# A change to a kernel

A Trainium2 kernel in Tile for eight cores. Each change is traced through the code before it is run; then its result is given, and at the end why.

## The inputs

From the reference program:

~~~python
kernel_name = 'mk_seq_preln_d1_jaxref_r8_7a6895'
_drawn_inputs = setup_float32
def setup_float32(seed: int=0):
    np.random.seed(seed)
    _w = jnp.asarray
    def _L0_attn_setup():
        import jax, jax.numpy as jnp
        import numpy as np
        HEAD_SIZE = 64
        key = jax.random.key(0)
        ks = jax.random.split(key, 5)
        B, N, D, H, E, O = (2, 256, 128, 16, HEAD_SIZE, 128)
        return {'query': jax.random.normal(ks[0], (B, N, D), dtype=jnp.float32), 'Wq': jax.random.normal(ks[1], (H, D, E), dtype=jnp.float32) / np.sqrt(D), 'Wk': jax.random.normal(ks[2], (H, D, E), dtype=jnp.float32) / np.sqrt(D), 'Wv': jax.random.normal(ks[3], (H, D, E), dtype=jnp.float32) / np.sqrt(D), 'Wp': jax.random.normal(ks[4], (H * E, O), dtype=jnp.float32) / np.sqrt(H * E), 'bp': jnp.zeros((O,), dtype=jnp.float32)}
    _L0_attn_in = _L0_attn_setup()
    def _L0_ffn_setup():
        import jax, jax.numpy as jnp
        import numpy as np
        EPS = 1e-06
        N_EXPERTS = 8
        def _rms_norm(x, scale, eps=EPS):
            mean_sq = jnp.mean(x.astype(jnp.float32) ** 2, axis=-1, keepdims=True)
            s = scale.astype(jnp.float32) * jax.lax.rsqrt(mean_sq + eps)
            return x * s.astype(x.dtype)
        def _dist2(x, y):
            nx = jnp.sum(x ** 2, axis=-1)[..., :, None]
            ny = jnp.sum(y ** 2, axis=-1)[..., None, :]
            return nx + ny - 2.0 * (x @ y.T)
        key = jax.random.key(0)
        ks = jax.random.split(key, 5)
        dim, hidden, E = (128, 256, N_EXPERTS)
        x = jax.random.normal(ks[0], (4, 256, dim), dtype=jnp.float32)
        scale = jnp.ones((dim,), dtype=jnp.float32)
        centroids = jax.random.normal(ks[1], (E, dim), dtype=jnp.float32)
        up_w = jax.random.normal(ks[2], (E, dim, hidden * 2), dtype=jnp.float32) * dim ** (-0.5)
        down_w = jax.random.normal(ks[3], (E, hidden, dim), dtype=jnp.float32) * hidden ** (-0.5)
        return {'x': x, 'scale': scale, 'centroids': centroids, 'up_w': up_w, 'down_w': down_w}
    _L0_ffn_in = _L0_ffn_setup()
    _d = {'L0_attn_query': _L0_attn_in['query'], 'L0_attn_Wq': _L0_attn_in['Wq'], 'L0_attn_Wk': _L0_attn_in['Wk'], 'L0_attn_Wv': _L0_attn_in['Wv'], 'L0_attn_Wp': _L0_attn_in['Wp'], 'L0_attn_bp': _L0_attn_in['bp'], 'L0_ffn_scale': _L0_ffn_in['scale'], 'L0_ffn_centroids': _L0_ffn_in['centroids'], 'L0_ffn_up_w': _L0_ffn_in['up_w'], 'L0_ffn_down_w': _L0_ffn_in['down_w']}
    _x0 = _d['L0_attn_query']
    _d['L0_attn_query'] = jax.random.normal(jax.random.fold_in(jax.random.key(0), 1), (8, 512, 128), dtype=_x0.dtype)
    del _x0
    return _d
def setup_float32(seed=0):
    import zlib
    import numpy as np
    out = dict(_drawn_inputs(seed))
    spreads = {'L0_attn_bp': (0.0, 0.1), 'L0_ffn_scale': (1.0, 0.2)}
    factors = {}
    for name, (base, spread) in spreads.items():
        noise = np.random.default_rng([zlib.crc32(name.encode()), seed]).standard_normal(out[name].shape)
        drawn = base * np.exp(spread * noise) if base else spread * noise
        out[name] = jnp.asarray(drawn.astype(out[name].dtype))
    for name, factor in factors.items():
        out[name] = (out[name] * factor).astype(out[name].dtype)
    return out
def setup_inputs():
    return {k: jnp.asarray(v).astype(jnp.bfloat16) for k, v in setup_float32(0).items()}
~~~

## The kernel

This version passes the check below.

~~~python
import numpy as np
import concourse.bass as bass
import concourse.tile as tile
from concourse import mybir
from concourse.masks import make_identity
from concourse.kernels.custom_comms.mesh import tile_mesh_allgather_device
F32 = mybir.dt.float32
BF16 = mybir.dt.bfloat16
U32 = mybir.dt.uint32
ALU = mybir.AluOpType
ACT = mybir.ActivationFunctionType
AX = mybir.AxisListType
PSUM = bass.MemoryType.PSUM
def input_shard_spec():
    return {"L0_attn_query": (("core_a", "core_b", "hbm"), None, None)}
def kernel(tc, ins, outs):
    nc = tc.nc
    x_d = ins["L0_attn_query"]
    out = outs[0]
    N, D, H, E, NE, HID = 512, 128, 16, 64, 8, 256
    NC = N // 128
    with (
        tc.tile_pool(name="const", bufs=1) as cp,
        tc.tile_pool(name="work", bufs=3) as wp,
        tc.tile_pool(name="ps_s", bufs=2, space=PSUM) as ps_s,
        tc.tile_pool(name="ps_o", bufs=2, space=PSUM) as ps_o,
        tc.tile_pool(name="ps_m", bufs=2, space=PSUM) as ps_m,
    ):
        ident = cp.tile([128, 128], BF16, name="ident")
        make_identity(nc, ident[:])
        identf = cp.tile([128, 128], F32, name="identf")
        make_identity(nc, identf[:])
        x_sb = cp.tile([128, NC, D], BF16, name="x_sb")
        nc.sync.dma_start(out=x_sb[:], in_=x_d[0].rearrange("(c p) d -> p c d", p=128))
        wq = cp.tile([128, H, E], BF16, name="wq")
        wk = cp.tile([128, H, E], BF16, name="wk")
        wv = cp.tile([128, H, E], BF16, name="wv")
        nc.scalar.dma_start(out=wq[:], in_=ins["L0_attn_Wq"].rearrange("h d e -> d h e"))
        nc.sync.dma_start(out=wk[:], in_=ins["L0_attn_Wk"].rearrange("h d e -> d h e"))
        nc.gpsimd.dma_start(out=wv[:], in_=ins["L0_attn_Wv"].rearrange("h d e -> d h e"))
        wpj = cp.tile([128, 8, 128], BF16, name="wpj")
        wp_v = ins["L0_attn_Wp"].rearrange("(e c hl) o -> hl e c o", e=E, hl=2)
        for hl in range(2):
            nc.sync.dma_start(out=wpj[hl * 64:(hl + 1) * 64], in_=wp_v[hl])
        bp = cp.tile([128, 128], BF16, name="bp")
        nc.sync.dma_start(out=bp[:], in_=ins["L0_attn_bp"][:].unsqueeze(0).to_broadcast([128, 128]))
        scl = cp.tile([128, 1], BF16, name="scl")
        nc.sync.dma_start(out=scl[:], in_=ins["L0_ffn_scale"][:].unsqueeze(1))
        cen = cp.tile([NE, 128], BF16, name="cen")
        nc.sync.dma_start(out=cen[:], in_=ins["L0_ffn_centroids"][:, :])
        upw = cp.tile([128, NE, 2 * HID], BF16, name="upw")
        nc.gpsimd.dma_start(out=upw[:], in_=ins["L0_ffn_up_w"].rearrange("e d h -> d e h"))
        dnw = cp.tile([128, NE, 2, 128], BF16, name="dnw")
        nc.gpsimd.dma_start(out=dnw[:], in_=ins["L0_ffn_down_w"].rearrange("e (k p) d -> p e k d", p=128))
        mhalf = cp.tile([128, 8], F32, name="mhalf")
        nc.gpsimd.memset(mhalf[:], -0.5)
        iota8 = cp.tile([128, 8], F32, name="iota8")
        nc.gpsimd.iota(iota8[:], pattern=[[1, 8]], base=0, channel_multiplier=0,
                       allow_small_or_imprecise_dtypes=True)
        xf = cp.tile([128, NC, D], F32, name="xf")
        mv = cp.tile([128, NC, 2], F32, name="mv")
        rstd = cp.tile([128, NC], F32, name="rstd")
        for c in range(NC):
            st = wp.tile([128, 6], F32, name="st")
            nc.vector.bn_stats(st[:], x_sb[:, c, :])
            nc.vector.bn_aggr(mv[:, c, :], st[:])
        ve = cp.tile([128, NC], F32, name="ve")
        nc.vector.tensor_scalar(ve[:], mv[:, :, 1], 1e-5, None, ALU.add)
        nc.gpsimd.tensor_tensor(rstd[:], ve[:], mhalf[:, 0:NC], ALU.pow)
        xn = cp.tile([128, NC, D], BF16, name="xn")
        for c in range(NC):
            nc.vector.tensor_scalar(xn[:, c, :], x_sb[:, c, :], mv[:, c, 0:1], rstd[:, c:c + 1],
                                    ALU.subtract, ALU.mult)
        xnT = cp.tile([128, N], BF16, name="xnT")
        pt = ps_m.tile([128, N], BF16, name="m")
        for c in range(NC):
            nc.tensor.transpose(pt[:, c * 128:(c + 1) * 128], xn[:, c, :], ident[:])
        nc.vector.tensor_copy(xnT[:], pt[:])
        xb = cp.tile([128, NC, D], F32, name="xb")
        for c in range(NC):
            nc.gpsimd.tensor_tensor(xb[:, c, :], x_sb[:, c, :], bp[:], ALU.add)
        cT = cp.tile([128, NE], F32, name="cT")
        cenf = cp.tile([NE, 128], F32, name="cenf")
        nc.vector.tensor_copy(cenf[:], cen[:])
        pc = ps_m.tile([128, 512], F32, name="m")
        nc.tensor.transpose(pc[:, 0:NE], cenf[:], identf[0:NE, 0:NE])
        sclf = cp.tile([128, 1], F32, name="sclf")
        nc.vector.tensor_copy(sclf[:], scl[:])
        nc.vector.tensor_scalar(cT[:], pc[:, 0:NE], sclf[:], 2.0, ALU.mult, ALU.mult)
        c2 = cp.tile([128, NE], F32, name="c2")
        nc.scalar.activation(c2[:], pc[:, 0:NE], ACT.Square)
        negones = cp.tile([128, 128], F32, name="negones")
        nc.gpsimd.memset(negones[:], -1.0)
        vv = cp.tile([128, NC, H, E + 1], BF16, name="vv")
        nc.gpsimd.memset(vv[:, :, :, E:E + 1], 1.0)
        wvf = wv[:].rearrange("p h e -> p (h e)")
        for c in range(NC):
            for g in range(2):
                pv = ps_m.tile([128, 512], F32, name="m")
                nc.tensor.matmul(pv[:], xnT[:, c * 128:(c + 1) * 128], wvf[:, g * 512:(g + 1) * 512],
                                 start=True, stop=True)
                nc.vector.tensor_copy(vv[:, c, g * 8:(g + 1) * 8, 0:E],
                                      pv[:].rearrange("p (h e) -> p h e", e=E))
        qT = cp.tile([128, 8, N], BF16, name="qT")
        kT = cp.tile([128, 8, N], BF16, name="kT")
        for p in range(8):
            for (w, dst) in ((wq, qT), (wk, kT)):
                pq = ps_m.tile([128, 512], F32, name="m")
                nc.tensor.matmul(pq[:], w[:, 2 * p:2 * p + 2, :].rearrange("p h e -> p (h e)"), xnT[:],
                                 start=True, stop=True)
                nc.vector.tensor_copy(dst[:, p, :], pq[:])
        res = cp.tile([128, NC, D], BF16, name="res")
        for half in range(2):
            q0 = half * 256
            on = wp.tile([128, 2, H, E], BF16, name="on", bufs=2)
            for p in range(8):
                pp = wp.tile([128, 2, 2, 2, 256], BF16, name="pp")
                for u in range(2):
                    s = ps_s.tile([128, 2, 2, 256], F32, name="s")
                    for mm in range(2):
                        m0 = (u * 2 + mm) * 128
                        for hl in range(2):
                            r = slice(hl * 64, hl * 64 + 64)
                            nc.tensor.matmul(s[:, hl, mm, :], kT[r, p, m0:m0 + 128],
                                             qT[r, p, q0:q0 + 256], start=True, stop=True)
                    nc.scalar.activation(pp[:, u], s[:], ACT.Exp, scale=0.125)
                o = ps_o.tile([128, 2, 2, E + 1], F32, name="o")
                for c in range(2):
                    for hl in range(2):
                        for m in range(4):
                            nc.tensor.matmul(o[:, c, hl, :], pp[:, m // 2, hl, m % 2, c * 128:(c + 1) * 128],
                                             vv[:, m, 2 * p + hl, :], start=(m == 0), stop=(m == 3))
                rc = wp.tile([128, 2, 2, 1], F32, name="rc")
                nc.vector.reciprocal(rc[:], o[:, :, :, E:E + 1])
                nc.vector.tensor_tensor(on[:, :, 2 * p:2 * p + 2, :], o[:, :, :, 0:E],
                                        rc[:].to_broadcast([128, 2, 2, E]), ALU.mult)
            for c in range(2):
                ci = half * 2 + c
                oT = wp.tile([128, 8, 128], BF16, name="oT")
                for g in range(2):
                    po = ps_m.tile([128, 4, 128], BF16, name="m")
                    for j in range(4):
                        k = g * 4 + j
                        nc.tensor.transpose(po[:, j, :], on[:, c, 2 * k:2 * k + 2, :].rearrange("p h e -> p (h e)"),
                                            ident[:])
                    nc.vector.tensor_copy(oT[:, g * 4:(g + 1) * 4, :], po[:])
                px = ps_m.tile([128, 512], F32, name="m")
                for k in range(8):
                    nc.tensor.matmul(px[:, 0:128], oT[:, k, :], wpj[:, k, :], start=(k == 0), stop=(k == 7))
                x1 = wp.tile([128, 128], F32, name="x1")
                nc.vector.tensor_tensor(x1[:], px[:, 0:128], xb[:, ci, :], ALU.add)
                st = wp.tile([128, 6], F32, name="st")
                mv2 = wp.tile([128, 2], F32, name="mv2")
                nc.vector.bn_stats(st[:], x1[:])
                nc.vector.bn_aggr(mv2[:], st[:])
                t2 = wp.tile([128, 2], F32, name="t2")
                nc.vector.tensor_scalar(t2[:, 0:1], mv2[:, 1:2], 1e-5, None, ALU.add)
                nc.vector.tensor_scalar(t2[:, 1:2], mv2[:, 1:2], 1.0 + 1e-6, 1e-11, ALU.mult, ALU.add)
                r2 = wp.tile([128, 2], F32, name="r2")
                nc.gpsimd.tensor_tensor(r2[:], t2[:], mhalf[:, 0:2], ALU.pow)
                xs = wp.tile([128, 128], F32, name="xs")
                nc.vector.tensor_scalar(xs[:], x1[:], mv2[:, 0:1], r2[:, 0:1], ALU.subtract, ALU.mult)
                xh = wp.tile([128, 128], F32, name="xh")
                nc.vector.tensor_scalar(xh[:], x1[:], mv2[:, 0:1], r2[:, 1:2], ALU.subtract, ALU.mult)
                ph = ps_m.tile([128, 512], F32, name="m")
                nc.tensor.transpose(ph[:, 0:128], xh[:], identf[:])
                xhTf = wp.tile([128, 128], F32, name="xhTf")
                nc.vector.tensor_copy(xhTf[:], ph[:, 0:128])
                xhT = wp.tile([128, 128], BF16, name="xhT")
                nc.vector.tensor_scalar(xhT[:], ph[:, 0:128], sclf[:], None, ALU.mult)
                pr = ps_m.tile([128, 512], F32, name="m")
                nc.tensor.matmul(pr[:, 0:NE], xhTf[:], cT[:], start=True, stop=False)
                nc.tensor.matmul(pr[:, 0:NE], negones[:], c2[:], start=False, stop=True)
                sc = wp.tile([128, 8], F32, name="sc")
                nc.vector.tensor_copy(sc[:], pr[:, 0:NE])
                mx = wp.tile([128, 8], F32, name="mx")
                nc.vector.max(mx[:], sc[:])
                ix = wp.tile([128, 8], U32, name="ix")
                nc.vector.max_index(ix[:], mx[:], sc[:])
                ixf = wp.tile([128, 1], F32, name="ixf")
                nc.vector.tensor_copy(ixf[:], ix[:, 0:1])
                oh = wp.tile([128, 8], F32, name="oh")
                nc.vector.tensor_scalar(oh[:], iota8[:], ixf[:], None, ALU.is_equal)
                acc = wp.tile([128, 128], F32, name="acc")
                nc.vector.tensor_tensor(acc[:], x1[:], xs[:], ALU.add)
                for e in range(NE):
                    pu = ps_m.tile([128, 4, 128], F32, name="m")
                    for j in range(4):
                        nc.tensor.matmul(pu[:, j, :], upw[:, e, j * 128:(j + 1) * 128], xhT[:],
                                         start=True, stop=True)
                    tg = wp.tile([128, 2, 128], BF16, name="tg")
                    nc.scalar.activation(tg[:], pu[:, 2:4, :], ACT.Tanh, scale=0.5)
                    hg = wp.tile([128, 2, 128], BF16, name="hg")
                    nc.vector.scalar_tensor_tensor(hg[:], tg[:], 1.0, pu[:, 2:4, :], ALU.add, ALU.mult)
                    hh = wp.tile([128, 2, 128], BF16, name="hh")
                    nc.vector.scalar_tensor_tensor(hh[:], hg[:], 0.5, pu[:, 0:2, :], ALU.mult, ALU.mult)
                    py = ps_m.tile([128, 512], F32, name="m")
                    for k in range(2):
                        nc.tensor.matmul(py[:, 0:128], hh[:, k, :], dnw[:, e, k, :], start=(k == 0), stop=(k == 1))
                    nc.vector.scalar_tensor_tensor(acc[:], py[:, 0:128], oh[:, e:e + 1], acc[:], ALU.mult, ALU.add)
                nc.vector.tensor_copy(res[:, ci, :], acc[:])
        every = cp.tile([128, 8, NC * D], BF16, name="every")
        tile_mesh_allgather_device(tc, every[:], res[:].rearrange("p c d -> p (c d)"), "R p f -> S p R f",
                                   replica_groups=[list(range(8))])
        for c in range(NC):
            nc.sync.dma_start(out=out[:, c * 128:(c + 1) * 128, :].rearrange("b p d -> p b d"),
                              in_=every[:, :, c * 128:(c + 1) * 128])
~~~

## The check

Each version is built for the chip and then run in the instruction-level simulator with its race detector on. The run must end, and the outputs must be finite and agree with the reference within bounds. A version can fail by a data race, a semaphore race, a deadlock, NaN or inf, wrong values, a read of memory that it has not written, or a refusal by the build. The simulator fills memory that was never written with NaN and refuses most reads of bytes that still belong to an earlier tile. Tile gives a tile its slot at its first write; tiles of one tag take their slots in the order in which the code first writes them, while other ready work may be reordered; a deadlock over slots is found when the kernel is built. The race detector takes semaphore waits and drains, with what follows from them, as order. Queue order serves between TensorE's matmuls and transposes, except in the row-tile case below; on another engine it does not order a compute instruction's write after an earlier compute instruction's read, whatever the distance. It also counts as data races, when nothing orders them, two engines on one PSUM bank and 32-partition quadrant, reads included; two matmuls from different row tiles of one tiling mode into one bank and quadrant; and two Pool instructions in which different Q7 cores both read or both write the same 16 partitions, the cores being counted from each operand's start partition. A wait on an engine's compute instruction covers its earlier compute instructions. Most reads of SBUF or PSUM bytes last written under another tensor's name are refused, padding included.

## Change 1, to the kernel above

~~~diff
--- before.py
+++ after.py
@@ -1,4 +1,3 @@
-import numpy as np
 import concourse.bass as bass
 import concourse.tile as tile
 from concourse import mybir
@@ -6,170 +5,168 @@
 from concourse.kernels.custom_comms.mesh import tile_mesh_allgather_device
 F32 = mybir.dt.float32
 BF16 = mybir.dt.bfloat16
+I32 = mybir.dt.int32
 U32 = mybir.dt.uint32
 ALU = mybir.AluOpType
 ACT = mybir.ActivationFunctionType
 AX = mybir.AxisListType
 PSUM = bass.MemoryType.PSUM
+N, D, H, E, NE, HID = 512, 128, 16, 64, 8, 256
+NC = N // 128
+PHASES = ((0, 1), (2,), (3,))
+KRMS = (1.0 + 1e-6) ** -0.5
 def input_shard_spec():
     return {"L0_attn_query": (("core_a", "core_b", "hbm"), None, None)}
 def kernel(tc, ins, outs):
     nc = tc.nc
-    x_d = ins["L0_attn_query"]
     out = outs[0]
-    N, D, H, E, NE, HID = 512, 128, 16, 64, 8, 256
-    NC = N // 128
     with (
         tc.tile_pool(name="const", bufs=1) as cp,
-        tc.tile_pool(name="work", bufs=3) as wp,
+        tc.tile_pool(name="work", bufs=2) as wp,
         tc.tile_pool(name="ps_s", bufs=2, space=PSUM) as ps_s,
         tc.tile_pool(name="ps_o", bufs=2, space=PSUM) as ps_o,
         tc.tile_pool(name="ps_m", bufs=2, space=PSUM) as ps_m,
     ):
-        ident = cp.tile([128, 128], BF16, name="ident")
-        make_identity(nc, ident[:])
-        identf = cp.tile([128, 128], F32, name="identf")
-        make_identity(nc, identf[:])
         x_sb = cp.tile([128, NC, D], BF16, name="x_sb")
-        nc.sync.dma_start(out=x_sb[:], in_=x_d[0].rearrange("(c p) d -> p c d", p=128))
         wq = cp.tile([128, H, E], BF16, name="wq")
         wk = cp.tile([128, H, E], BF16, name="wk")
         wv = cp.tile([128, H, E], BF16, name="wv")
+        wpj = cp.tile([128, 8, 128], BF16, name="wpj")
+        bp = cp.tile([128, 128], BF16, name="bp")
+        scl = cp.tile([128, 1], BF16, name="scl")
+        cen = cp.tile([NE, 128], BF16, name="cen")
+        upw = cp.tile([128, NE, 2 * HID], BF16, name="upw")
+        dnw = cp.tile([128, 2, NE, 128], BF16, name="dnw")
+        nc.sync.dma_start(out=x_sb[:], in_=ins["L0_attn_query"][0].rearrange("(p c) d -> p c d", c=NC))
         nc.scalar.dma_start(out=wq[:], in_=ins["L0_attn_Wq"].rearrange("h d e -> d h e"))
         nc.sync.dma_start(out=wk[:], in_=ins["L0_attn_Wk"].rearrange("h d e -> d h e"))
-        nc.gpsimd.dma_start(out=wv[:], in_=ins["L0_attn_Wv"].rearrange("h d e -> d h e"))
-        wpj = cp.tile([128, 8, 128], BF16, name="wpj")
+        nc.sync.dma_start(out=wv[:], in_=ins["L0_attn_Wv"].rearrange("h d e -> d h e"))
+        nc.sync.dma_start(out=bp[:], in_=ins["L0_attn_bp"][:].unsqueeze(0).to_broadcast([128, 128]))
+        nc.sync.dma_start(out=scl[:], in_=ins["L0_ffn_scale"][:].unsqueeze(1))
+        nc.sync.dma_start(out=cen[:], in_=ins["L0_ffn_centroids"][:, :])
         wp_v = ins["L0_attn_Wp"].rearrange("(e c hl) o -> hl e c o", e=E, hl=2)
         for hl in range(2):
             nc.sync.dma_start(out=wpj[hl * 64:(hl + 1) * 64], in_=wp_v[hl])
-        bp = cp.tile([128, 128], BF16, name="bp")
-        nc.sync.dma_start(out=bp[:], in_=ins["L0_attn_bp"][:].unsqueeze(0).to_broadcast([128, 128]))
-        scl = cp.tile([128, 1], BF16, name="scl")
-        nc.sync.dma_start(out=scl[:], in_=ins["L0_ffn_scale"][:].unsqueeze(1))
-        cen = cp.tile([NE, 128], BF16, name="cen")
-        nc.sync.dma_start(out=cen[:], in_=ins["L0_ffn_centroids"][:, :])
-        upw = cp.tile([128, NE, 2 * HID], BF16, name="upw")
-        nc.gpsimd.dma_start(out=upw[:], in_=ins["L0_ffn_up_w"].rearrange("e d h -> d e h"))
-        dnw = cp.tile([128, NE, 2, 128], BF16, name="dnw")
-        nc.gpsimd.dma_start(out=dnw[:], in_=ins["L0_ffn_down_w"].rearrange("e (k p) d -> p e k d", p=128))
+        nc.sync.dma_start(out=upw[:], in_=ins["L0_ffn_up_w"].rearrange("e d h -> d e h"))
+        for k in range(2):
+            nc.sync.dma_start(out=dnw[:, k],
+                              in_=ins["L0_ffn_down_w"][:, k * 128:(k + 1) * 128, :].rearrange("e p d -> p e d"))
+        ident = cp.tile([128, 128], BF16, name="ident")
+        make_identity(nc, ident[:])
         mhalf = cp.tile([128, 8], F32, name="mhalf")
         nc.gpsimd.memset(mhalf[:], -0.5)
-        iota8 = cp.tile([128, 8], F32, name="iota8")
-        nc.gpsimd.iota(iota8[:], pattern=[[1, 8]], base=0, channel_multiplier=0,
-                       allow_small_or_imprecise_dtypes=True)
-        xf = cp.tile([128, NC, D], F32, name="xf")
         mv = cp.tile([128, NC, 2], F32, name="mv")
         rstd = cp.tile([128, NC], F32, name="rstd")
+        ve = cp.tile([128, NC], F32, name="ve")
+        xn = cp.tile([128, NC, D], BF16, name="xn")
+        xnT = cp.tile([128, N], BF16, name="xnT")
+        pt = ps_m.tile([128, N], BF16, name="m")
         for c in range(NC):
             st = wp.tile([128, 6], F32, name="st")
             nc.vector.bn_stats(st[:], x_sb[:, c, :])
             nc.vector.bn_aggr(mv[:, c, :], st[:])
-        ve = cp.tile([128, NC], F32, name="ve")
         nc.vector.tensor_scalar(ve[:], mv[:, :, 1], 1e-5, None, ALU.add)
         nc.gpsimd.tensor_tensor(rstd[:], ve[:], mhalf[:, 0:NC], ALU.pow)
-        xn = cp.tile([128, NC, D], BF16, name="xn")
         for c in range(NC):
             nc.vector.tensor_scalar(xn[:, c, :], x_sb[:, c, :], mv[:, c, 0:1], rstd[:, c:c + 1],
                                     ALU.subtract, ALU.mult)
-        xnT = cp.tile([128, N], BF16, name="xnT")
-        pt = ps_m.tile([128, N], BF16, name="m")
-        for c in range(NC):
             nc.tensor.transpose(pt[:, c * 128:(c + 1) * 128], xn[:, c, :], ident[:])
         nc.vector.tensor_copy(xnT[:], pt[:])
+        vv = cp.tile([128, NC, H, E + 1], BF16, name="vv")
+        nc.gpsimd.memset(vv[:, :, :, E:E + 1], 1.0)
+        identf = cp.tile([128, 128], F32, name="identf")
+        make_identity(nc, identf[:])
+        iota8 = cp.tile([128, 8], U32, name="iota8")
+        nc.gpsimd.iota(iota8[:], pattern=[[1, 8]], base=0, channel_multiplier=0)
+        negones = cp.tile([128, 128], F32, name="negones")
+        nc.gpsimd.memset(negones[:], -1.0)
         xb = cp.tile([128, NC, D], F32, name="xb")
         for c in range(NC):
             nc.gpsimd.tensor_tensor(xb[:, c, :], x_sb[:, c, :], bp[:], ALU.add)
-        cT = cp.tile([128, NE], F32, name="cT")
-        cenf = cp.tile([NE, 128], F32, name="cenf")
-        nc.vector.tensor_copy(cenf[:], cen[:])
-        pc = ps_m.tile([128, 512], F32, name="m")
-        nc.tensor.transpose(pc[:, 0:NE], cenf[:], identf[0:NE, 0:NE])
-        sclf = cp.tile([128, 1], F32, name="sclf")
-        nc.vector.tensor_copy(sclf[:], scl[:])
-        nc.vector.tensor_scalar(cT[:], pc[:, 0:NE], sclf[:], 2.0, ALU.mult, ALU.mult)
-        c2 = cp.tile([128, NE], F32, name="c2")
-        nc.scalar.activation(c2[:], pc[:, 0:NE], ACT.Square)
-        negones = cp.tile([128, 128], F32, name="negones")
-        nc.gpsimd.memset(negones[:], -1.0)
-        vv = cp.tile([128, NC, H, E + 1], BF16, name="vv")
-        nc.gpsimd.memset(vv[:, :, :, E:E + 1], 1.0)
-        wvf = wv[:].rearrange("p h e -> p (h e)")
-        for c in range(NC):
-            for g in range(2):
-                pv = ps_m.tile([128, 512], F32, name="m")
+        qT = cp.tile([128, 8, N], BF16, name="qT")
+        kT = cp.tile([128, 8, N], BF16, name="kT")
+        def qk(p):
+            for (w, dst) in ((wq, qT), (wk, kT)):
+                pq = ps_m.tile([128, 512], BF16, name="m")
+                nc.tensor.matmul(pq[:], w[:, 2 * p:2 * p + 2, :].rearrange("p h e -> p (h e)"), xnT[:],
+                                 start=True, stop=True)
+                if p == 0 and w is wk:
+                    nc.scalar.copy(dst[:, p, :], pq[:])
+                else:
+                    nc.vector.tensor_copy(dst[:, p, :], pq[:])
+        def vproj(g):
+            wvf = wv[:].rearrange("p h e -> p (h e)")
+            for c in range(NC):
+                pv = ps_m.tile([128, 512], BF16, name="m")
                 nc.tensor.matmul(pv[:], xnT[:, c * 128:(c + 1) * 128], wvf[:, g * 512:(g + 1) * 512],
                                  start=True, stop=True)
-                nc.vector.tensor_copy(vv[:, c, g * 8:(g + 1) * 8, 0:E],
-                                      pv[:].rearrange("p (h e) -> p h e", e=E))
-        qT = cp.tile([128, 8, N], BF16, name="qT")
-        kT = cp.tile([128, 8, N], BF16, name="kT")
-        for p in range(8):
-            for (w, dst) in ((wq, qT), (wk, kT)):
-                pq = ps_m.tile([128, 512], F32, name="m")
-                nc.tensor.matmul(pq[:], w[:, 2 * p:2 * p + 2, :].rearrange("p h e -> p (h e)"), xnT[:],
-                                 start=True, stop=True)
-                nc.vector.tensor_copy(dst[:, p, :], pq[:])
-        res = cp.tile([128, NC, D], BF16, name="res")
-        for half in range(2):
-            q0 = half * 256
-            on = wp.tile([128, 2, H, E], BF16, name="on", bufs=2)
-            for p in range(8):
-                pp = wp.tile([128, 2, 2, 2, 256], BF16, name="pp")
-                for u in range(2):
-                    s = ps_s.tile([128, 2, 2, 256], F32, name="s")
-                    for mm in range(2):
-                        m0 = (u * 2 + mm) * 128
-                        for hl in range(2):
-                            r = slice(hl * 64, hl * 64 + 64)
-                            nc.tensor.matmul(s[:, hl, mm, :], kT[r, p, m0:m0 + 128],
-                                             qT[r, p, q0:q0 + 256], start=True, stop=True)
-                    nc.scalar.activation(pp[:, u], s[:], ACT.Exp, scale=0.125)
-                o = ps_o.tile([128, 2, 2, E + 1], F32, name="o")
-                for c in range(2):
-                    for hl in range(2):
-                        for m in range(4):
-                            nc.tensor.matmul(o[:, c, hl, :], pp[:, m // 2, hl, m % 2, c * 128:(c + 1) * 128],
-                                             vv[:, m, 2 * p + hl, :], start=(m == 0), stop=(m == 3))
-                rc = wp.tile([128, 2, 2, 1], F32, name="rc")
-                nc.vector.reciprocal(rc[:], o[:, :, :, E:E + 1])
-                nc.vector.tensor_tensor(on[:, :, 2 * p:2 * p + 2, :], o[:, :, :, 0:E],
-                                        rc[:].to_broadcast([128, 2, 2, E]), ALU.mult)
-            for c in range(2):
-                ci = half * 2 + c
-                oT = wp.tile([128, 8, 128], BF16, name="oT")
-                for g in range(2):
-                    po = ps_m.tile([128, 4, 128], BF16, name="m")
-                    for j in range(4):
-                        k = g * 4 + j
-                        nc.tensor.transpose(po[:, j, :], on[:, c, 2 * k:2 * k + 2, :].rearrange("p h e -> p (h e)"),
-                                            ident[:])
-                    nc.vector.tensor_copy(oT[:, g * 4:(g + 1) * 4, :], po[:])
+                nc.vector.tensor_copy(vv[:, c, g * 8:(g + 1) * 8, 0:E], pv[:].rearrange("p (h e) -> p h e", e=E))
+        sclf = cp.tile([128, 1], F32, name="sclf")
+        cT = cp.tile([128, NE], F32, name="cT")
+        c2 = cp.tile([128, NE], F32, name="c2")
+        def router_consts():
+            cenf = cp.tile([NE, 128], F32, name="cenf")
+            nc.vector.tensor_copy(cenf[:], cen[:])
+            pc = ps_m.tile([128, 512], F32, name="m")
+            nc.tensor.transpose(pc[:, 0:NE], cenf[:], identf[0:NE, 0:NE])
+            nc.vector.tensor_scalar(sclf[:], scl[:], KRMS, None, ALU.mult)
+            nc.vector.tensor_scalar(cT[:], pc[:, 0:NE], sclf[:], 2.0, ALU.mult, ALU.mult)
+            nc.scalar.activation(c2[:], pc[:, 0:NE], ACT.Square)
+        def scores(c, p):
+            pp = wp.tile([128, 2, 4, 128], BF16, name="pp", bufs=4)
+            s = ps_s.tile([128, 2, 4, 128], F32, name="s")
+            for m in range(4):
+                for hl in range(2):
+                    r = slice(hl * 64, hl * 64 + 64)
+                    nc.tensor.matmul(s[:, hl, m, :], kT[r, p, m * 128:(m + 1) * 128],
+                                     qT[r, p, c * 128:(c + 1) * 128], start=True, stop=True)
+            nc.scalar.activation(pp[:], s[:], ACT.Exp, scale=0.125)
+            return pp
+        def av(p, pp, o):
+            for hl in range(2):
+                for m in range(4):
+                    nc.tensor.matmul(o[:, hl, :], pp[:, hl, m, :], vv[:, m, 2 * p + hl, :],
+                                     start=(m == 0), stop=(m == 3))
+        rcs = cp.tile([128, NC * H // 4, 4], F32, name="rcs")
+        def ffn(chunks, oT, mine, tail):
+            nt = len(chunks)
+            T = nt * 128
+            mvs, x1s, sks, ohs, Ds = [], [], [], [], []
+            xm = wp.tile([128, NE, T], BF16, name="xm")
+            xhb = wp.tile([128, nt, 128], BF16, name="xhb")
+            for c in range(nt):
+                ci = chunks[c]
                 px = ps_m.tile([128, 512], F32, name="m")
                 for k in range(8):
-                    nc.tensor.matmul(px[:, 0:128], oT[:, k, :], wpj[:, k, :], start=(k == 0), stop=(k == 7))
+                    nc.tensor.matmul(px[:, 0:128], oT[:, c, k, :], wpj[:, k, :], start=(k == 0), stop=(k == 7))
                 x1 = wp.tile([128, 128], F32, name="x1")
                 nc.vector.tensor_tensor(x1[:], px[:, 0:128], xb[:, ci, :], ALU.add)
                 st = wp.tile([128, 6], F32, name="st")
                 mv2 = wp.tile([128, 2], F32, name="mv2")
                 nc.vector.bn_stats(st[:], x1[:])
                 nc.vector.bn_aggr(mv2[:], st[:])
-                t2 = wp.tile([128, 2], F32, name="t2")
-                nc.vector.tensor_scalar(t2[:, 0:1], mv2[:, 1:2], 1e-5, None, ALU.add)
-                nc.vector.tensor_scalar(t2[:, 1:2], mv2[:, 1:2], 1.0 + 1e-6, 1e-11, ALU.mult, ALU.add)
                 r2 = wp.tile([128, 2], F32, name="r2")
-                nc.gpsimd.tensor_tensor(r2[:], t2[:], mhalf[:, 0:2], ALU.pow)
-                xs = wp.tile([128, 128], F32, name="xs")
-                nc.vector.tensor_scalar(xs[:], x1[:], mv2[:, 0:1], r2[:, 0:1], ALU.subtract, ALU.mult)
+                ve2 = wp.tile([128, 1], F32, name="ve2")
+                nc.vector.tensor_scalar(ve2[:], mv2[:, 1:2], 1e-11 / (1.0 + 1e-6), None, ALU.add)
+                nc.gpsimd.tensor_tensor(r2[:, 1:2], ve2[:], mhalf[:, 0:1], ALU.pow)
+                yield
                 xh = wp.tile([128, 128], F32, name="xh")
                 nc.vector.tensor_scalar(xh[:], x1[:], mv2[:, 0:1], r2[:, 1:2], ALU.subtract, ALU.mult)
+                nc.gpsimd.tensor_copy(xhb[:, c, :], xh[:])
+                ve3 = wp.tile([128, 1], F32, name="ve3")
+                nc.gpsimd.tensor_scalar(ve3[:], mv2[:, 1:2], 1e-5, None, ALU.add)
+                nc.gpsimd.tensor_tensor(r2[:, 0:1], ve3[:], mhalf[:, 0:1], ALU.pow)
+                xs = wp.tile([128, 128], F32, name="xs")
+                nc.gpsimd.tensor_scalar(xs[:], x1[:], mv2[:, 0:1], r2[:, 0:1], ALU.subtract, ALU.mult)
+                sk = wp.tile([128, 128], F32, name="sk", bufs=3)
+                sks.append(sk)
                 ph = ps_m.tile([128, 512], F32, name="m")
                 nc.tensor.transpose(ph[:, 0:128], xh[:], identf[:])
-                xhTf = wp.tile([128, 128], F32, name="xhTf")
-                nc.vector.tensor_copy(xhTf[:], ph[:, 0:128])
-                xhT = wp.tile([128, 128], BF16, name="xhT")
-                nc.vector.tensor_scalar(xhT[:], ph[:, 0:128], sclf[:], None, ALU.mult)
+                xhT = wp.tile([128, 128], F32, name="xhT")
+                nc.vector.tensor_copy(xhT[:], ph[:, 0:128])
+                yield
                 pr = ps_m.tile([128, 512], F32, name="m")
-                nc.tensor.matmul(pr[:, 0:NE], xhTf[:], cT[:], start=True, stop=False)
+                nc.tensor.matmul(pr[:, 0:NE], xhT[:], cT[:], start=True, stop=False)
                 nc.tensor.matmul(pr[:, 0:NE], negones[:], c2[:], start=False, stop=True)
                 sc = wp.tile([128, 8], F32, name="sc")
                 nc.vector.tensor_copy(sc[:], pr[:, 0:NE])
@@ -177,31 +174,128 @@
                 nc.vector.max(mx[:], sc[:])
                 ix = wp.tile([128, 8], U32, name="ix")
                 nc.vector.max_index(ix[:], mx[:], sc[:])
-                ixf = wp.tile([128, 1], F32, name="ixf")
-                nc.vector.tensor_copy(ixf[:], ix[:, 0:1])
-                oh = wp.tile([128, 8], F32, name="oh")
-                nc.vector.tensor_scalar(oh[:], iota8[:], ixf[:], None, ALU.is_equal)
-                acc = wp.tile([128, 128], F32, name="acc")
-                nc.vector.tensor_tensor(acc[:], x1[:], xs[:], ALU.add)
-                for e in range(NE):
-                    pu = ps_m.tile([128, 4, 128], F32, name="m")
-                    for j in range(4):
-                        nc.tensor.matmul(pu[:, j, :], upw[:, e, j * 128:(j + 1) * 128], xhT[:],
-                                         start=True, stop=True)
-                    tg = wp.tile([128, 2, 128], BF16, name="tg")
-                    nc.scalar.activation(tg[:], pu[:, 2:4, :], ACT.Tanh, scale=0.5)
-                    hg = wp.tile([128, 2, 128], BF16, name="hg")
-                    nc.vector.scalar_tensor_tensor(hg[:], tg[:], 1.0, pu[:, 2:4, :], ALU.add, ALU.mult)
-                    hh = wp.tile([128, 2, 128], BF16, name="hh")
-                    nc.vector.scalar_tensor_tensor(hh[:], hg[:], 0.5, pu[:, 0:2, :], ALU.mult, ALU.mult)
-                    py = ps_m.tile([128, 512], F32, name="m")
-                    for k in range(2):
-                        nc.tensor.matmul(py[:, 0:128], hh[:, k, :], dnw[:, e, k, :], start=(k == 0), stop=(k == 1))
-                    nc.vector.scalar_tensor_tensor(acc[:], py[:, 0:128], oh[:, e:e + 1], acc[:], ALU.mult, ALU.add)
-                nc.vector.tensor_copy(res[:, ci, :], acc[:])
-        every = cp.tile([128, 8, NC * D], BF16, name="every")
-        tile_mesh_allgather_device(tc, every[:], res[:].rearrange("p c d -> p (c d)"), "R p f -> S p R f",
-                                   replica_groups=[list(range(8))])
-        for c in range(NC):
-            nc.sync.dma_start(out=out[:, c * 128:(c + 1) * 128, :].rearrange("b p d -> p b d"),
-                              in_=every[:, :, c * 128:(c + 1) * 128])
+                oh = wp.tile([128, 8], F32, name="oh", bufs=3)
+                nc.vector.tensor_tensor(oh[:], iota8[:], ix[:, 0:1].to_broadcast([128, 8]), ALU.is_equal)
+                ohs.append(oh)
+                dg = wp.tile([128, NE, 128], BF16, name="dg")
+                if tail:
+                    for e in range(NE):
+                        nc.vector.tensor_scalar(dg[:, e, :], ident[:], oh[:, e:e + 1], None, ALU.mult)
+                else:
+                    nc.gpsimd.affine_select(out=dg[:], in_=oh[:].unsqueeze(2).to_broadcast([128, NE, 128]),
+                                            compare_op=ALU.is_equal, fill=0.0, base=0,
+                                            pattern=[[0, NE], [1, 128]], channel_multiplier=-1)
+                nc.gpsimd.tensor_tensor(sk[:], x1[:], xs[:], ALU.add)
+                yield
+                for g in range(2):
+                    pm = ps_m.tile([128, 4, 128], BF16, name="m")
+                    nc.tensor.matmul(pm[:], xhb[:, c, :], dg[:, g * 4:(g + 1) * 4, :], start=True, stop=True)
+                    if g == 0:
+                        nc.vector.tensor_scalar(xm[:, 0:4, c * 128:(c + 1) * 128], pm[:], sclf[:], None, ALU.mult)
+                    else:
+                        nc.scalar.activation(xm[:, 4:8, c * 128:(c + 1) * 128], pm[:], ACT.Copy, scale=sclf[:])
+                yield
+            hh = wp.tile([128, 2, T], BF16, name="hh")
+            for j in range(2):
+                pu = ps_m.tile([128, 2, T], F32, name="m")
+                for ag in (1, 0):
+                    for e in range(NE):
+                        nc.tensor.matmul(pu[:, ag, :], upw[:, e, ag * 256 + j * 128:ag * 256 + j * 128 + 128],
+                                         xm[:, e, :], start=(e == 0), stop=(e == NE - 1))
+                tg = wp.tile([128, T], BF16, name="tg")
+                nc.scalar.activation(tg[:], pu[:, 1, :], ACT.Tanh, scale=0.5)
+                hg = wp.tile([128, T], BF16, name="hg")
+                nc.vector.scalar_tensor_tensor(hg[:], tg[:], 1.0, pu[:, 1, :], ALU.add, ALU.mult)
+                nc.vector.scalar_tensor_tensor(hh[:, j, :], hg[:], 0.5, pu[:, 0, :], ALU.mult, ALU.mult)
+                yield
+            for c in range(nt):
+                acc = sks[c]
+                for g in range(2):
+                    py = ps_m.tile([128, 4, 128], F32, name="m")
+                    for j in range(2):
+                        nc.tensor.matmul(py[:], hh[:, j, c * 128:(c + 1) * 128], dnw[:, j, g * 4:(g + 1) * 4, :],
+                                         start=(j == 0), stop=(j == 1))
+                    for e4 in range(4):
+                        e = g * 4 + e4
+                        dst = mine[:, c, :] if e == NE - 1 else acc[:]
+                        nc.vector.scalar_tensor_tensor(dst, py[:, e4, :], ohs[c][:, e:e + 1], acc[:],
+                                                       ALU.mult, ALU.add)
+                yield
+        out_v = out.rearrange("b (p c) d -> p b c d", c=NC)
+        units = []
+        for ph, chunks in enumerate(PHASES):
+            for p in range(8):
+                for c in range(len(chunks)):
+                    units.append((ph, c, p))
+        ons, oTs, mines = [], [], []
+        for ph, chunks in enumerate(PHASES):
+            nt = len(chunks)
+            ons.append(cp.tile([128, nt, H, E], BF16, name=f"on{ph}"))
+            oTs.append(cp.tile([128, nt, 8, 128], BF16, name=f"oT{ph}"))
+            mines.append(cp.tile([128, nt, 128], BF16, name=f"mine{ph}"))
+        def finish_phase(ph):
+            chunks = PHASES[ph]
+            nt = len(chunks)
+            yield from ffn(chunks, oTs[ph], mines[ph], ph == len(PHASES) - 1)
+            every = cp.tile([128, 8, nt * 128], BF16, name=f"every{ph}")
+            tile_mesh_allgather_device(tc, every[:], mines[ph][:].rearrange("p c d -> p (c d)"), "R p f -> S p R f",
+                                       replica_groups=[list(range(8))])
+            nc.sync.dma_start(out=out_v[:, :, chunks[0]:chunks[0] + nt, :],
+                              in_=every[:].rearrange("p r (c d) -> p r c d", d=128))
+        def transposes(i):
+            ph = units[i][0]
+            po = ps_m.tile([128, 4, 128], BF16, name="m")
+            four = sorted(units[i - 3:i + 1], key=lambda u: (u[1], u[2]))
+            for k, (_, c, p) in enumerate(four):
+                nc.tensor.transpose(po[:, k, :], ons[ph][:, c, 2 * p:2 * p + 2, :].rearrange("p h e -> p (h e)"),
+                                    ident[:])
+            cs = sorted({u[1] for u in four})
+            p0, p1 = four[0][2], four[-1][2] + 1
+            nc.vector.tensor_copy(oTs[ph][:, cs[0]:cs[-1] + 1, p0:p1, :],
+                                  po[:].rearrange("p (c k) d -> p c k d", c=len(cs)))
+        bg = []
+        qk(0)
+        pps = {0: scores(units[0][1], 0), 1: scores(units[1][1], 0)}
+        vproj(0)
+        qk(1)
+        pend = None
+        for i, (ph, c, p) in enumerate(units):
+            if i + 2 < len(units):
+                pps[i + 2] = scores(PHASES[units[i + 2][0]][units[i + 2][1]], units[i + 2][2])
+            if i % 2 == 0:
+                o = ps_o.tile([128, 4, E + 1], F32, name="o")
+            av(p, pps.pop(i), o[:, (i % 2) * 2:(i % 2) * 2 + 2, :])
+            if pend is not None:
+                transposes(pend)
+                pend = None
+            if ph == 0 and c == 0 and p + 2 < 8:
+                qk(p + 2)
+            if ph == 0 and c == 1 and p == 0:
+                vproj(1)
+            if ph == 0 and c == 1 and p == 2:
+                router_consts()
+            if i % 2 == 1:
+                rc = rcs[:, i // 2, :]
+                nc.vector.reciprocal(rc.unsqueeze(2), o[:, :, E:E + 1])
+                if len(PHASES[ph]) == 2:
+                    dst = ons[ph][:, :, 2 * p:2 * p + 2, :]
+                else:
+                    dst = ons[ph][:, :, 2 * p - 2:2 * p + 2, :].rearrange("p c (a b) e -> p (c a) b e", a=2)
+                nc.vector.tensor_tensor(dst, o[:, :, 0:E].rearrange("p (a b) e -> p a b e", a=2),
+                                        rc.rearrange("p (a b) -> p a b", a=2).unsqueeze(3).to_broadcast([128, 2, 2, E]),
+                                        ALU.mult)
+            if i % 4 == 3:
+                pend = i
+            for g in list(bg):
+                try:
+                    next(g)
+                except StopIteration:
+                    bg.remove(g)
+            last = i + 1 == len(units) or units[i + 1][0] != ph
+            if last:
+                transposes(pend)
+                pend = None
+                bg.append(finish_phase(ph))
+        for g in bg:
+            for _ in g:
+                pass
~~~

### Trace

1. Hunks in order.
- Globals: sizes move to module level; `PHASES = ((0, 1), (2,), (3,))` and `KRMS` are new; `work` drops to `bufs=2`.
- Loads: `x_sb` takes `"(p c) d -> p c d"`; `dnw` becomes `[128, 2, NE, 128]`, loaded in two DMAs; most loads move to sync.
- Setup: `iota8` becomes U32, and `identf` and `negones` move later.
- `qk`, `vproj`: the `ps_m` tiles `pq`, `pv` become BF16; one copy goes to ScalarE.
- `router_consts`: `sclf` now carries KRMS.
- `scores`, `av`: one query chunk per unit; `s` is `[128, 2, 4, 128]`, and `o` is `[128, 4, 65]` shared by two units.
- `ffn`: a generator; one-hot dispatch through `dg`, `pm` (BF16 PSUM) and `xm`; up and down projections change.
- `finish_phase`, `transposes`, main loop: three phases, three allgathers, interleaved generators.

2. Does the token order stay consistent? `x_sb[p, c]` is token 4p+c. Keys, values and queries all come from the same `xn`, and a softmax sum does not depend on key order. `out_v = out.rearrange("b (p c) d -> p b c d", c=NC)` uses the same map, so chunk 2, partition 5 returns to token 22. Consistent.

3. PSUM budget: `s` is 2·4·128·4 = 4096 bytes, two banks, times 2 bufs is 4 banks. `ps_o` has 2 and `ps_m` has 2. `pu` in phase 0 is 2·256·4 = 2048 bytes, one bank. The total is 8, exactly the eight banks.

4. Could row tiles collide in `s`? hl=0 uses partitions 0-63 and writes `s[:, 0]`, bytes 0-2047, the first bank. hl=1 uses partitions 64-127 and writes the second bank. Two row tiles never write one bank of the tile; the line `s[:, hl, m, :]` settles it.

5. Do shared `o` groups lose sums? `o` lies in one bank (1040 bytes). Unit 0 finishes its hl=0 group, then hl=1; unit 1 follows in columns 130-259. Each `start=(m == 0)` clears the bits of the bank but not the data, and no earlier group adds again. Sums survive, and the reciprocal is taken at odd i.

6. Producer order of q and k. Before the loop: `qk(0)`, scores of units 0 and 1 (p=0), `qk(1)`. At i=0, scores of unit 2 (p=1) read `qk(1)`, then `qk(2)` runs. At i=2, unit 4 (p=2) reads it. At i=10 (p=5), `qk(7)` runs; unit 14 is scored at i=12. `vproj(1)` at i=1 precedes p=4, whose heads 8 and 9 come at i=8. `router_consts()` at i=5 precedes the first `ffn` step at i=16. No read precedes its writer.

7. `transposes` at i=3: units sort to (c0,p0),(c0,p1),(c1,p0),(c1,p1), and the copy to `oTs[0][:, 0:2, 0:2, :]` splits `(c k)` with c=2. In phase 1, i=19: four p of one chunk, p0=0, p1=4, c=1. At i=15 `pend` is flushed under `last` before `finish_phase(0)` is appended. For phase 1 the `on` write covers heads `2*p-2` to `2*p+1` with p odd, four heads for two units. Correct.

8. Can slots deadlock? Phase 0's generator yields 4 per chunk, 2 for j and 2 for the down chunks: 12. Eight nexts fall in phase 1's units, the rest in phase 2's. Phase 1's generator takes the third `sk` and `oh` of 3 bufs, while phase 0's two live. Phase 2's fourth are written after phase 0 has ended, in the final drain. `xm` has two slots for phases 0 and 1, and phase 2 comes after. `ps_m` tiles have their readers issued without a yield between. No cycle appears.

9. Router numerics. Old scale: (var(1+1e-6)+1e-11)^-0.5 = KRMS·(var+1e-11/(1+1e-6))^-0.5. `ve2` gives the second factor, and `sclf` holds scl·KRMS, used once in `cT` and once in `xm`. `c2` stays the squared unscaled centroid. Equivalent.

10. Dispatch: `dg[p, e, f]` is oh[p, e] where f−p=0, else 0, so `pm` is the transposed xh with tokens of other experts zeroed. Summing over e in `pu` leaves the chosen expert. `py[:, e4]` uses `dnw[:, j, e]`, and `ohs` selects. `iota8` and `ix` are both U32. Correct in value.

11. Are the new PSUM operands legal? `pq = ps_m.tile([128, 512], BF16, name="m")` is the output of `nc.tensor.matmul(pq[:], ..., start=True, stop=True)`; `pv` and `pm` are the same. The old kernel had F32 in the first two and used BF16 only as a `transpose` destination (`pt`, `po`). The Trainium skill's PSUM page states that TensorE writes fp32 into PSUM on trn2, except that transposes write the input dtype uncast; bf16 matmul output is a later chip's feature. These three are ordinary matmuls with weights or `dg` as operand, with no transpose mode.

12. Is anything in the code exempting them? `start=True, stop=True` makes each a single-instruction group, so no low-precision accumulation follows, but the output dtype itself is what the rule names. No flag is passed. The printed lines do not show whether the builder enforces the rule. If it tolerated the form, rounding would match the bf16 copy that follows, so values would be unchanged.

13. Other operands: `scale=sclf[:]` is a `[128,1]` pointer, which ScalarE takes. Pool instructions touch SBUF only: `xhb`, `ve3`, `xs`, `sk`, `dg`. Each `scalar_tensor_tensor` has one PSUM tensor. `dst` for e=7 is `mine`, BF16 in SBUF. All full-partition starts are 0, so Pool cores match.

14. Weighing: order, slots, banks and values close. The one operand against a stated trn2 rule is the BF16 PSUM output of non-transpose matmuls, first met at `qk(0)`, on every schedule. The forecast is a refusal at build; the remaining chance is that the builder accepts a single-shot bf16 result, in which case nothing else found would stop it.

Verdict before the run: the build refuses it (chance of passing: 35 in 100).

### Result

The version was refused by the build.

~~~text
AssertionError: matmul output must be fp32 out.dtype=bfloat16
~~~

## Trying a fix

Step 11 found this fault: the message's `out.dtype=bfloat16` is the dtype of `pq`, first met in `qk(0)`, and `pv` and `pm` carry the same slip. Each needs an F32 tile; the BF16 rounding belongs in the copies that follow. `pt` and `po` are transpose destinations and stay.

~~~diff
--- before.py
+++ after.py
@@ -88,5 +88,5 @@
         def qk(p):
             for (w, dst) in ((wq, qT), (wk, kT)):
-                pq = ps_m.tile([128, 512], BF16, name="m")
+                pq = ps_m.tile([128, 512], F32, name="m")
                 nc.tensor.matmul(pq[:], w[:, 2 * p:2 * p + 2, :].rearrange("p h e -> p (h e)"), xnT[:],
                                  start=True, stop=True)
@@ -98,5 +98,5 @@
             wvf = wv[:].rearrange("p h e -> p (h e)")
             for c in range(NC):
-                pv = ps_m.tile([128, 512], BF16, name="m")
+                pv = ps_m.tile([128, 512], F32, name="m")
                 nc.tensor.matmul(pv[:], xnT[:, c * 128:(c + 1) * 128], wvf[:, g * 512:(g + 1) * 512],
                                  start=True, stop=True)
@@ -189,5 +189,5 @@
                 yield
                 for g in range(2):
-                    pm = ps_m.tile([128, 4, 128], BF16, name="m")
+                    pm = ps_m.tile([128, 4, 128], F32, name="m")
                     nc.tensor.matmul(pm[:], xhb[:, c, :], dg[:, g * 4:(g + 1) * 4, :], start=True, stop=True)
                     if g == 0:
~~~

All ordinary matmuls now write F32. Each changed tile takes 512 times 4, that is 2048 bytes, exactly one bank, so the total stays at eight banks and the tag's slots are unchanged. The readers already convert to BF16 in SBUF. The remaining risk is a second fault behind the refusal: the broadcast input of `affine_select`, the U32 comparison, `ACT.Copy` with a pointer scale, or the three allgathers. None shows as wrong in the code. Chance of passing: 77 in 100.

The patched version passed the check.

The pass confirms that F32 tiles for `pq`, `pv` and `pm` cure the fault and that nothing behind the refusal fails the check; the patched version was not run on a chip. No hunk was tested alone. The BF16 PSUM outputs are given up, while the `dg` dispatch, the three phases and the interleaving stay. Turning the dispatch into transposes of masked tokens would be another place to mend, for `pm` only.

## Why change 1 failed

The deciding rule is that an ordinary matmul on trn2 writes fp32 into PSUM, while a transpose writes its input dtype uncast. The build's assertion gives the half on matmuls, and the Trainium skill's PSUM page states both halves. Before the change the lines were protected because every ordinary matmul wrote an F32 tile, and the BF16 PSUM tiles `pt` and `po` were written only by `nc.tensor.transpose`.

On a chip. The build refuses this version, so no program exists and nothing reaches a chip.

The trace in hindsight. Step 11 decided it, and step 14 placed the first meeting at `qk(0)`, which fits the code order. Step 1's inventory is loose: only the loads of `wv`, `upw` and `dnw` move to sync, the others that use sync being there already, and `negones`, which stood after `xb`, now stands before it. Recounted: 4 + 2 + 2 = 8 banks, 1040 bytes for `o`, 12 yields in phase 0. Step 12 left open whether the builder enforces the dtype; the message settles that it does. Its idea that values would be unchanged if the form were tolerated is untested, since no BF16 matmul output ran. The refusal did not test the orders and slots of steps 6 to 8; the patched version keeps them all and passes, as it does the router and the `dg` dispatch of steps 9 and 10.

To carry over. When a change turns a PSUM tile to BF16, check which TensorE instruction writes it: on trn2 a matmul's output must be fp32, and only a transpose may write its 2-byte input dtype.
